# A change to a kernel

A Trainium2 kernel in raw Bass for eight cores. Each change is traced through the code before it is run; then its result is given, and at the end why.

## The inputs

From the reference program:

~~~python
kernel_name = 'mk_sandwich_d1_jaxref_2048_8c7254'
def setup_inputs(seed: int = 0):
    np.random.seed(seed)
    _w = jnp.asarray
    def _L0_attn_setup():
        import jax, jax.numpy as jnp
        import numpy as np
        HIDDEN = 2048
        HEADS = 16
        HEAD_DIM = HIDDEN // HEADS
        NEG = -10000000000.0
        key = jax.random.key(seed)
        k1, k2, k3 = jax.random.split(key, 3)
        x = jax.random.normal(k1, (2, 2048, HIDDEN), dtype=jnp.float32)
        w_qkv = jax.random.normal(k2, (HIDDEN, 3 * HIDDEN), dtype=jnp.float32) / np.sqrt(HIDDEN)
        w_out = jax.random.normal(k3, (HIDDEN, HIDDEN), dtype=jnp.float32) / np.sqrt(HIDDEN)
        return {'x': x, 'w_qkv': w_qkv, 'w_out': w_out}
    _L0_attn_in = _L0_attn_setup()
    def _L0_ffn_setup():
        import jax, jax.numpy as jnp
        import numpy as np
        NUM_EXPERTS = 8
        RANK = 16
        TOP_K = 2
        SCALING = 32.0 / RANK
        IN_F = 2048
        OUT_F = 2048
        key = jax.random.key(seed)
        k1, k2, k3, k4, k5 = jax.random.split(key, 5)
        B, T = (4, 2048)
        x = jax.random.normal(k1, (B, T, IN_F), dtype=jnp.float32)
        bound_w = 1.0 / np.sqrt(IN_F)
        weight = jax.random.uniform(k2, (OUT_F, IN_F), jnp.float32, -bound_w, bound_w)
        lora_A = jax.random.uniform(k3, (NUM_EXPERTS, RANK, IN_F), jnp.float32, -bound_w, bound_w)
        lora_B = 0.02 * jax.random.normal(k4, (NUM_EXPERTS, OUT_F, RANK), dtype=jnp.float32)
        router_w = jax.random.uniform(k5, (NUM_EXPERTS, IN_F), jnp.float32, -bound_w, bound_w)
        return {'x': x, 'weight': weight, 'lora_A': lora_A, 'lora_B': lora_B, 'router_w': router_w}
    _L0_ffn_in = _L0_ffn_setup()
    _d = {
        "L0_attn_x": _L0_attn_in["x"],
        "L0_attn_w_qkv": _L0_attn_in["w_qkv"],
        "L0_attn_w_out": _L0_attn_in["w_out"],
        "L0_ffn_weight": _L0_ffn_in["weight"],
        "L0_ffn_lora_A": _L0_ffn_in["lora_A"],
        "L0_ffn_lora_B": _L0_ffn_in["lora_B"],
        "L0_ffn_router_w": _L0_ffn_in["router_w"],
    }
    _x0 = _d["L0_attn_x"]
    _d["L0_attn_x"] = jax.random.normal(jax.random.fold_in(jax.random.key(seed), 1), (8, 2048, 2048), dtype=_x0.dtype)
    del _x0
    return _d
~~~

## The kernel

This version passes the check below. Parts that the changes do not touch are left out, as marked.

~~~python
import numpy as np
import ml_dtypes
import concourse.bass as bass
import concourse.mybir as mybir
from concourse.bass_utils import run_bass_kernel_spmd
from contextlib import ExitStack
F32 = mybir.dt.float32
BF16 = mybir.dt.bfloat16
U8 = mybir.dt.uint8
AF = mybir.ActivationFunctionType
ALU = mybir.AluOpType
S = 2048
D = 2048
H = 16
NT = 16
NCH = 16
NU = 32
EXP_BIAS = -20.0
EPS = 1e-5
QSCALE = float(1.0 / np.sqrt(128.0))
# ... lines 21 to 23 left out
KRING = 6
ATOMS = 24
QBLK = {0: 0, 4: 1}
KBLK = {1: 0, 5: 1}
# ... lines 28 to 30 left out
FIRST = [0]
for _u in range(NU):
    FIRST.append(FIRST[-1] + n_steps(_u))
NSLOT = FIRST[NU]
def slot_of(u, j):
    qb = u % 4
    per = 2 * qb + 2
    a, k = divmod(j, per)
    kinds = [("D0", 4 * qb), ("D1", 4 * qb + 2)]
    pairs = [("P", i) for i in range(0, 4 * qb, 2)]
    seq = pairs[:1] + kinds + pairs[1:]
    return a, seq[k][0], seq[k][1], k == 0, k == per - 1
def tiles_of(kind, i):
    if kind == "P":
        return ((i, 0, 0), (i + 1, 512, 0))
    if kind == "D0":
        return ((i, 0, 0), (i + 1, 512, 1))
    return ((i, 0, 2), (i + 1, 256, 3))
def closes(u, j, m, q):
    per = 2 * (u % 4) + 2
    for k in range(j, j - j % per + per):
        a, kind, i, first, last = slot_of(u, k)
        for n, (key, place, q0) in enumerate(tiles_of(kind, i)):
            for r in range(q0, 4):
# ... lines 55 to 68 stand in the diff
    while g >= FIRST[u + 1]:
        u += 1
    return u, g - FIRST[u]
def masks_before(g):
    n = 0
    for k in range(g):
        u, j = unit_step(k)
        if slot_of(u, j)[1] != "P":
            n += 1
    return n
# ... lines 79 to 86 stand in the diff
        self.mv = nc.alloc_semaphore(kind + "_mv")
        self.ln = nc.alloc_semaphore(kind + "_ln")
        self.rstd = nc.alloc_semaphore(kind + "_rstd")
        self.nmr = nc.alloc_semaphore(kind + "_nmr")
def build_program():
    nc = bass.Bass("TRN2", target_bir_lowering=False,
                   dynamic_dma_scratch_size=16384)
    x_in = nc.dram_tensor("x", [S, D], F32, kind="ExternalInput").ap()
    wqkv = nc.dram_tensor("wqkv", [8, NPIECE, 128, 2048], F32, kind="ExternalInput").ap()
    w_out = nc.dram_tensor("w_out", [D, D], F32, kind="ExternalInput").ap()
    weightT = nc.dram_tensor("weightT", [D, D], F32, kind="ExternalInput").ap()
    at_in = nc.dram_tensor("at", [128, NCH * 136], F32, kind="ExternalInput").ap()
    bflat_in = nc.dram_tensor("bflat", [128, D], F32, kind="ExternalInput").ap()
    x2_d = nc.dram_tensor("x2_d", [S, D], F32, kind="Internal").ap()
    out = nc.dram_tensor("out", [S, D], F32, kind="ExternalOutput").ap()
# ... lines 102 to 105 left out
        np.eye(128, dtype=ml_dtypes.bfloat16).view(np.uint8),
        np.triu(np.ones((128, 128))).astype(ml_dtypes.bfloat16).view(np.uint8),
        cvals.view(np.uint8)], axis=1)
# ... lines 109 to 117 stand in the diff
    ld_sat = sem("ld_sat")
    ld_sbf = sem("ld_sbf")
    ld_xr = [sem("ld_xr0"), sem("ld_xr1")]
# ... lines 121 to 125 left out
    L1, L2, L3, L4 = [LnSems(nc, k) for k in ("ln1", "ln2", "ln3", "ln4")]
    dve_xln = sem("dve_xln")
    act_xln = sem("act_xln")
    pe_xt = sem("pe_xt")
# ... lines 130 to 139 stand in the diff
    act_exp = sem("act_exp")
    dve_mask = sem("dve_mask")
    pe_av = sem("pe_av")
    dve_rcp = sem("dve_rcp")
    dve_att = sem("dve_att")
# ... lines 145 to 160 left out
    def at(name, shape, dtype, offset):
        return nc.alloc_sbuf_tensor_at(name, shape, dtype, offset=base + offset)
    XT = at("XT", [128, 32768], BF16, 0)
    AT = at("AT", [128, 32768], BF16, 65536)
    WR = at("WR", [128, 8 * 2048], BF16, 131072)
    KR = at("KR", [128, 2 * KRING * 512], BF16, 163840)
    VR = at("VR", [128, KRING * 4 * 258], BF16, 176128)
    QR = at("QR", [128, 2 * 2 * 512], BF16, 188512)
    EX = at("EX", [128, ERING * 1024], BF16, 192608)
    AS = at("AS", [128, 4 * 512], BF16, 202848)
# ... lines 171 to 173 left out
    srcp = at("srcp", [128, 8], F32, 212608)
# ... lines 175 to 177 left out
    sat = at("sat", [128, NCH * 136], BF16, 184320)
# ... lines 179 to 189 left out
    with ExitStack() as ph:
        P_s = ph.enter_context(nc.psum_tensor("P_s", [128, 2048], F32))
        P_O = ph.enter_context(nc.psum_tensor("P_O", [128, 1024], F32))
        P_j = ph.enter_context(nc.psum_tensor("P_j", [128, 1024], F32))
# ... lines 194 to 197 left out
    with ExitStack() as ph:
        P_f1 = ph.enter_context(nc.psum_tensor("P_f1", [128, 1024], F32))
        P_f2 = ph.enter_context(nc.psum_tensor("P_f2", [128, 1024], F32))
        P_x = ph.enter_context(nc.psum_tensor("P_x", [128, 512], F32))
        P_u = ph.enter_context(nc.psum_tensor("P_u", [128, 512], F32))
        P_f0 = ph.enter_context(nc.psum_tensor("P_f0", [128, 1024], F32))
    sid = cbuf[:, 0:256].bitcast(BF16)
    stri = cbuf[:, 256:512].bitcast(BF16)
    scon = cbuf[:, 512:544].bitcast(F32)
    EBIAS = scon[:, 0:1]
    EPSC = scon[:, 1:2]
    xT4 = XT[:].rearrange("p (q c f) -> p q c f", q=4, c=16)
# ... lines 210 to 232 left out
    def x_slot(t):
        k = t % 4 if 4 <= t < 8 else 4 + t % 4
        return xio[:, 2048 * k:2048 * k + 2048]
    def xln(t):
        if t < 12:
            return XT[:, 24576 + 2048 * (t % 4):24576 + 2048 * (t % 4) + 2048]
        return WR[:, 2048 * (6 + t % 2):2048 * (6 + t % 2) + 2048]
    def piece(p, k):
        s = (NPIECE * p + k) % WRING
        return WR[:, 2048 * s:2048 * s + 2048]
    def kt(u, a, i):
        r = (4 * (u // 4) + i // 4) % KRING
        o = (a * KRING + r) * 512 + 128 * (i % 4)
        return KR[:, o:o + 128]
    def vt(u, a, i):
        r = (4 * (u // 4) + i // 4) % KRING
        o = (r * 4 + i % 4) * 258 + 129 * a
        return VR[:, o:o + 129]
    def qt(u, a, o):
        c = ((u % 2) * 2 + a) * 512
        return QR[:, c + o:c + 512]
    def ex(g):
        return EX[:, 1024 * (g % ERING):1024 * (g % ERING) + 1024]
    def o_acc(k):
        o = 512 * (k // 2) + 129 * (k % 2)
        return P_O[:, o:o + 129]
    def o_view(first, inner):
        whole = P_O[:]
# ... lines 261 to 272 stand in the diff
        s.dma_start(out=cbuf[:], in_=consts_t.ap()).then_inc(ld_c, 16)
        def load_x(t):
            if t >= 8:
# ... lines 276 to 302 stand in the diff
                s.wait_ge(dve_att, n + 1)
                s.dma_start_transpose(out=aT4[:, 4 * (u % 4):4 * (u % 4) + 4, 2 * (u // 4) + a, :],
                                      in_=AS[:, 512 * (n % 4):512 * (n % 4) + 512]
                                      ).then_inc(ld_att[n % 4], 16)
        def load_xr(t):
            if t < 2:
                s.wait_ge(pe_av, NSLOT)
# ... lines 310 to 312 left out
            s.dma_start(out=xr[:, 2048 * (t % 2):2048 * (t % 2) + 2048],
                        in_=x_in[128 * t:128 * t + 128, :]).then_inc(ld_xr[t % 2], 16)
        load_xr(0)
        load_xr(1)
        for t in range(NT):
# ... lines 318 to 323 left out
            if t + 2 < NT:
# ... lines 325 to 331 left out
        s.wait_ge(act_xln2, NT)
        s.wait_ge(pe_o, 2 * NT)
        for t in range(3):
            load_x2(t)
        for t in range(NT - 1):
            s.wait_ge(dve_out, t + 1)
            s.dma_start(out=out[128 * t:128 * t + 128, :], in_=x2_slot(t)).then_inc(st_out[t % 4], 16)
            if t + 3 < NT:
                load_x2(t + 3)
        t = NT - 1
        for f in range(4):
            s.wait_ge(dve_out, NT + f)
# ... lines 344 to 348 left out
    def pool_program(g):
        def load_w(p, k):
            s = (NPIECE * p + k) % WRING
            g.dma_start(out=piece(p, k), in_=wqkv[p, k],
                        max_dma_last_dim=2048).then_inc(ld_w[s], 16)
        def load_wo(c, n, k):
            for i in range(n):
                g.dma_start(out=wo_chunk(c + i), in_=w_out[128 * (c + i):128 * (c + i) + 128, :],
                            max_dma_last_dim=2048).then_inc(ld_wo[k], 16)
        def load_wt(c, n, k):
# ... lines 359 to 371 stand in the diff
                    g.wait_ge(pe_pb, blk(4 * (p - 1) + 3, (0, 1, 3, 3)[k - 2]))
                load_w(p, k)
            if p == 1:
                g.dma_start(out=sbf[:], in_=bflat_in, max_dma_last_dim=2048).then_inc(ld_sbf, 16)
        g.wait_ge(pe_pb, blk(27, 5))
        load_wo(12, 2, 3)
        for q in range(3):
            g.wait_ge(pe_pb, blk(28 + q, 5))
            load_wo(4 * q, 4, q)
        g.wait_ge(pe_pb, blk(31, 5))
        load_wo(14, 2, 4)
        load_wt(0, 8, 0)
        g.wait_ge(pe_av, NSLOT)
        g.wait_ge(dve_att, 2 * NU)
        for k in range(4):
            g.wait_ge(ld_att[k], 16 * 16)
# ... lines 388 to 391 left out
    def vec_bn(v, L, n, srcs, k):
        for i, src in enumerate(srcs):
            ins = v.bn_stats(st(k, 6 * i, 6), src)
        ins.then_inc(L.bn, 1)
        v.wait_ge(L.bn, n + 1)
        v.bn_aggr(st(k, 24, 2), st(k, 0, 24)).then_inc(L.mv, 1)
    def vec_nmr(v, L, n, k):
        v.wait_ge(L.rstd, n + 1)
        v.tensor_scalar(st(k, 28), st(k, 24), st(k, 27), -1.0, ALU.mult, ALU.mult).then_inc(L.nmr, 1)
# ... lines 401 to 407 stand in the diff
        def tile_norm(t):
# ... lines 409 to 417 stand in the diff
        def tile_copy(t):
# ... lines 419 to 438 stand in the diff
        tile_copy(0)
        tile_norm(1)
        tile_stats(2)
        tile_copy(1)
        tile_norm(2)
        tile_stats(3)
        tile_copy(2)
        tile_norm(3)
        tile_copy(3)
        tile_stats(4)
        tile_norm(4)
        tile_stats(5)
        tile_norm(5)
        tile_copy(4)
        tile_stats(6)
# ... lines 454 to 522 stand in the diff
        att_copy(2 * NU - 1, NSLOT - 1)
        for t in range(NT):
            k = t % 2
# ... lines 526 to 530 left out
            for i in range(2):
                c = 2048 * k + 1024 * i
                ins = v.scalar_tensor_tensor(xr[:, c:c + 1024], hv[i], st(k, 27), xr[:, c:c + 1024],
                                             ALU.mult, ALU.add)
            ins.then_inc(dve_x2, 1)
# ... lines 536 to 538 left out
        def route(t):
# ... lines 540 to 544 left out
            v.tensor_scalar(snm[:, 0:1], stop8[:, 0:1], -1.0, None, ALU.mult).then_inc(dve_r, 1)
# ... lines 546 to 548 left out
            v.tensor_tensor(sw8[:], se8[:], ssel[:], ALU.mult).then_inc(dve_r, 1)
# ... lines 550 to 552 left out
            v.reciprocal(snm[:, 2:3], snm[:, 1:2]).then_inc(dve_r, 1)
            v.wait_ge(dve_r, 7 * t + 6)
            v.tensor_scalar(sw8[:], sw8[:], snm[:, 2:3], 2.0, ALU.mult, ALU.mult).then_inc(dve_r, 1)
# ... lines 556 to 559 left out
            wb = bass.AP(w.tensor, w.offset, [list(w.ap[0]), [1, 8], [0, 16]])
            v.tensor_tensor(su[:].rearrange("p (e r) -> p e r", r=16),
                            ax.rearrange("p (e r) -> p e r", r=16), wb, ALU.mult).then_inc(dve_u, 1)
# ... lines 563 to 568 left out
        def ff_stats(t, f):
            v.wait_ge(pe_q, 4 * t + f + 1)
            ins = v.bn_stats(st(t % 2, 6 * f, 6), ff_bank(t, f))
            if f == 3:
                ins.then_inc(L4.bn, 1)
                v.wait_ge(L4.bn, t + 1)
                v.bn_aggr(st(t % 2, 24, 2), st(t % 2, 0, 24)).then_inc(L4.mv, 1)
# ... lines 576 to 581 left out
        v.wait_ge(pe_av, NSLOT)
# ... lines 583 to 586 left out
        for t in range(NT):
# ... lines 588 to 590 left out
            if 1 <= t < NT - 1:
# ... lines 592 to 594 left out
            if 1 <= t < NT - 1:
                u_copy(t + 1)
            ff_stats(t, 3)
        t = NT - 1
        for f in range(4):
            v.wait_ge(act_x2s, f + 1)
            x2q = x2_slot(t)[:, 512 * f:512 * f + 512]
            v.scalar_tensor_tensor(x2q, ff_bank(t, f), st(t % 2, 27), x2q,
                                   ALU.mult, ALU.add).then_inc(dve_out, 1)
    def act_rstd(a, L, n, k):
        a.wait_ge(L.mv, n + 1)
        a.activation(st(k, 26), st(k, 25), AF.Ln, bias=EPSC, scale=1.0).then_inc(L.ln, 1)
        a.wait_ge(L.ln, n + 1)
        a.activation(st(k, 27), st(k, 26), AF.Exp, scale=-0.5).then_inc(L.rstd, 1)
# ... lines 609 to 620 stand in the diff
        def tile_copy(t):
            a.wait_ge(pe_xt, 2 * t + 2)
# ... lines 623 to 668 stand in the diff
            a.wait_ge(pe_s, g + 1)
            if g >= ERING:
# ... lines 671 to 689 stand in the diff
            a.wait_ge(ld_xr[k], 16 * (t // 2 + 1))
            a.activation(xr[:, 2048 * k:2048 * k + 2048], xr[:, 2048 * k:2048 * k + 2048], AF.Identity,
                         bias=st(k, 28), scale=1.0).then_inc(act_xs, 1)
            act_rstd(a, L3, t, 2 + k)
            if t >= 1:
                a.wait_ge(ld_x2T, 16 * t)
            a.activation(xln2[:], xr[:, 2048 * k:2048 * k + 2048], AF.Identity,
                         bias=st(2 + k, 28), scale=st(2 + k, 27)).then_inc(act_xln2, 1)
        def route(t):
            a.wait_ge(dve_r, 7 * t + 3)
            a.activation(se8[:], P_x[:, 0:8], AF.Exp, bias=snm[:, 0:1],
                         scale=1.0).then_inc(act_e8, 1)
        def ff_norm(t, f):
# ... lines 703 to 705 left out
            a.activation(sff[:, c:c + 512], ff_bank(t, f), AF.Identity, bias=st(t % 2, 28),
                         scale=st(t % 2, 27)).then_inc(act_ff, 1)
        route(0)
        route(1)
        for t in range(NT - 1):
            if 1 <= t:
                route(t + 1)
            act_rstd(a, L4, t, t % 2)
            for f in range(4):
                ff_norm(t, f)
        t = NT - 1
        act_rstd(a, L4, t, t % 2)
        a.wait_ge(ld_x2[t % 4], 16 * (t // 4 + 1))
        for f in range(4):
            x2q = x2_slot(t)[:, 512 * f:512 * f + 512]
# ... lines 721 to 729 stand in the diff
                if c == norm_cut(t) // 128:
                    pe.wait_ge(act_xln, t + 1)
                ins = pe.transpose(xTt[t % 2][:, 128 * c:128 * c + 128],
# ... lines 733 to 799 stand in the diff
                        pe.wait_ge(ld_w[w % WRING], 16 * (w // WRING + 1))
            if b in WPIECE:
                w = piece(p, WPIECE[b])
                for c in range(4 * q, 4 * q + 4):
                    ins = pe.matmul(bank, w[:, 128 * c:128 * c + 128], xT4[:, qb, c, :],
                                    start=(c == 0), stop=(c == 15))
            else:
                t = 2 * (b - 2) + q // 2
                for c in range(8 * (q % 2), 8 * (q % 2) + 8):
                    w = piece(p, 2 + c // 8)
                    ins = pe.matmul(bank[:, 256 * (q // 2):256 * (q // 2) + 256],
                                    xT4[:, qb, c, 128 * t:128 * t + 128],
                                    w[:, 256 * (c % 8):256 * (c % 8) + 256],
# ... lines 813 to 830 stand in the diff
                n = 512 - 128 * q0
                c = 1024 * (g % 2) + place
                ins = pe.matmul(P_s[:, c:c + n], kt(u, a, key), qt(u, a, 128 * q0),
                                start=True, stop=True)
            ins.then_inc(pe_s, 1)
        def values(u, j):
            g = FIRST[u] + j
            a, kind, i, first, last = slot_of(u, j)
            pe.wait_ge(act_exp, g + 1)
            if first and 2 * u + a >= 1:
                pe.wait_ge(dve_att, 2 * u + a)
            if kind != "P":
# ... lines 843 to 852 stand in the diff
                    c = place + 128 * (q - q0)
                    ins = pe.matmul(o_acc(q), e[:, c:c + 128], vt(u, a, key),
                                    start=(first and m == 0 and q % 2 == 0),
                                    stop=closes(u, j, m, q))
            ins.then_inc(pe_av, 1)
        def wait_att(qb):
            for n in (56 + 2 * qb, 57 + 2 * qb):
                pe.wait_ge(ld_att[n % 4], 16 * (n // 4 + 1))
        def out_half(t, h, c0, c1):
            acc = halves(t)[h]
            for c in range(c0, c1):
# ... lines 864 to 866 left out
                for f in range(2):
                    ins = pe.matmul(acc[:, 512 * f:512 * f + 512], aT4[:, t, c, :],
                                    wo_chunk(c)[:, 1024 * h + 512 * f:1024 * h + 512 * f + 512],
                                    start=(c == 0), stop=(c == 15))
            return ins
# ... lines 872 to 902 stand in the diff
                for k in range(ahead):
                    proj(u + 1, k)
                if g + 2 < NSLOT:
                    pe.wait_ge(act_exp, g + 1)
# ... lines 907 to 916 stand in the diff
                    if j == 0:
                        pe.wait_ge(dve_ev, blk(NU - 1, 5))
                        wait_att(0)
                    ins = out_half(0, 0, j, j + 1)
        ins.then_inc(pe_o, 1)
        values(NU - 1, n_steps(NU - 1) - 1)
        out_half(0, 1, 0, 16).then_inc(pe_o, 1)
        pe.wait_ge(dve_att, 2 * NU)
        for t in range(1, NT):
# ... lines 926 to 929 left out
            if t < NT - 1:
                for h in range(2):
                    out_half(t, h, 0, 16).then_inc(pe_o, 1)
            else:
                for c in range(NCH):
                    for h in range(2):
                        ins = out_half(t, h, c, c + 1)
                    if c == 3:
                        ins.then_inc(pe_wofree, 1)
                    elif c == 15:
                        ins.then_inc(pe_o, 2)
        def aux(t):
# ... lines 942 to 944 left out
            for c in range(NCH):
                ins = pe.matmul(P_x[:, 0:136], aT4[:, t, c, :], sat[:, 136 * c:136 * c + 136],
                                start=(c == 0), stop=(c == 15))
            ins.then_inc(pe_aux, 1)
# ... lines 949 to 954 left out
        def turn_u(t):
# ... lines 956 to 958 left out
            pe.transpose(P_u[:, 0:64].bitcast(BF16), su[:], sid).then_inc(pe_u, 1)
# ... lines 960 to 964 left out
        pe.wait_ge(dve_x2, NT - 1)
# ... lines 966 to 970 left out
        pe.wait_ge(dve_x2, NT)
# ... lines 972 to 986 left out
        for t in range(1, NT):
            for f in range(4):
# ... lines 989 to 993 left out
                if f == 0 and 1 <= t < NT - 1:
                    aux(t + 1)
                if f == 2 and 1 <= t < NT - 1:
# ... lines 997 to 1009 left out
def kernel(L0_attn_x, L0_attn_w_qkv, L0_attn_w_out, L0_ffn_weight,
# ... lines 1011 to 1025 left out
    at_a = np.concatenate([
        np.asarray(L0_ffn_router_w, np.float32).T,
        np.asarray(L0_ffn_lora_A, np.float32).reshape(128, D).T], axis=1)
    at_a = np.ascontiguousarray(at_a.reshape(16, 128, 136).transpose(1, 0, 2).reshape(128, 16 * 136))
    bflat_a = np.ascontiguousarray(
        np.asarray(L0_ffn_lora_B, np.float32).transpose(0, 2, 1).reshape(128, D))
# ... lines 1032 to 1041 left out
~~~

## The check

Each version is built for the chip and then run in the instruction-level simulator with its race detector on. The run must end, and the outputs must be finite and agree with the reference within bounds. A version can fail by a data race, a semaphore race, a deadlock, NaN or inf, wrong values, a read of memory that it has not written, or a refusal by the build. The simulator fills memory that was never written with NaN and refuses most reads of bytes that still belong to an earlier tile.

## Change 1, to the kernel above

~~~diff
--- before.py
+++ after.py
@@ -55,14 +55,49 @@
                 if r // 2 == q // 2 and (k, n, r) > (j, m, q):
                     return False
     return True
-LEAD = [("V", 0, 0), ("V", 0, 1), ("V", 0, 2), ("V", 0, 3), ("K", 0, 0), ("Q", 0, 0), ("K", 1, 0), ("Q", 1, 0)]
-LEAD_PIECE = {("Q", 0): 0, ("K", 0): 1, ("Q", 1): 4, ("K", 1): 5}
-NL = len(LEAD)
-PAIRS = [("V", 0, 0), ("K", 0, 0), ("Q", 0, 0), ("K", 1, 0), ("Q", 1, 0),
-         ("K", 0, 1), ("Q", 0, 1), ("V", 0, 1), ("K", 1, 1), ("Q", 1, 1)]
-NPB = len(PAIRS)
+NPT = 8
+CUT = (1024, 1024, 1024, 1024, 512, 512, 512, 512, 512, 512, 512, 512, 512, 512, 512, 512)
+GROUPS = [
+    (0, "V", 0, 0, 1, 0, "A"),
+    (0, "V", 0, 1, 1, 1, "A"),
+    (0, "V", 0, 2, 1, 2, "A"),
+    (0, "V", 0, 3, 1, 0, "A"),
+    (0, "K", 0, 0, 4, 1, "A"),
+    (0, "Q", 0, 0, 4, 2, "A"),
+    (0, "K", 1, 0, 4, 3, "A"),
+    (0, "Q", 1, 0, 4, 0, "A"),
+    (1, "V", 0, 0, 2, 1, "D"),
+    (1, "K", 0, 0, 2, 2, "D"),
+    (1, "Q", 0, 0, 2, 3, "D"),
+    (1, "K", 1, 0, 2, 0, "D"),
+    (1, "Q", 1, 0, 2, 1, "D"),
+    (1, "K", 0, 2, 2, 0, "D"),
+    (1, "Q", 0, 2, 2, 1, "D"),
+    (1, "V", 0, 2, 2, 0, "D"),
+    (1, "K", 1, 2, 2, 1, "D"),
+    (1, "Q", 1, 2, 2, 0, "D"),
+    (2, "V", 0, 0, 2, 1, "D"),
+    (2, "K", 0, 0, 2, 0, "D"),
+    (2, "Q", 0, 0, 2, 1, "D"),
+    (2, "K", 1, 0, 2, 0, "D"),
+    (2, "Q", 1, 0, 2, 1, "D"),
+    (2, "K", 0, 2, 2, 0, "D"),
+    (2, "Q", 0, 2, 2, 1, "D"),
+    (2, "V", 0, 2, 2, 0, "D"),
+    (2, "K", 1, 2, 2, 1, "D"),
+    (2, "Q", 1, 2, 2, 0, "D"),
+]
+PIECE = {("Q", 0): 0, ("K", 0): 1, ("Q", 1): 4, ("K", 1): 5}
+def evacuated(pick):
+    done = {"D": 0, "A": 0}
+    need = {"D": 0, "A": 0}
+    for i, g in enumerate(GROUPS):
+        done[g[6]] += 1
+        if pick(i, g):
+            need[g[6]] = done[g[6]]
+    return need
 def blk(u, b):
-    return 6 * (u - 2) + b + 1
+    return 6 * (u - 3) + b + 1
 WIDTH = {"P": 1024, "D0": 896, "D1": 384}
 def unit_step(g):
     u = 0
@@ -79,8 +114,6 @@
 def atoms_after(u, j):
     g = n_steps(u)
     return range(ATOMS * j // g, ATOMS * (j + 1) // g)
-def pairs_after(j):
-    return (5, 6) if j == 0 else (6 + j,)
 class LnSems:
     def __init__(self, nc, kind):
         self.bn = nc.alloc_semaphore(kind + "_bn")
@@ -109,9 +142,9 @@
     consts_t = nc.inline_tensor(np.ascontiguousarray(cpack), "consts")
     sem = nc.alloc_semaphore
     ld_c = sem("ld_c")
-    ld_x = [sem("ld_x%d" % k) for k in range(8)]
+    ld_x = [sem("ld_x%d" % k) for k in range(NT)]
     ld_w = [sem("ld_w%d" % k) for k in range(WRING)]
-    ld_xT = [sem("ld_xT0"), sem("ld_xT1")]
+    ld_xT = [sem("ld_xT%d" % k) for k in range(NT)]
     ld_att = [sem("ld_att%d" % k) for k in range(4)]
     ld_wo = [sem("ld_wo%d" % k) for k in range(5)]
     ld_wt = [sem("ld_wt%d" % k) for k in range(4)]
@@ -130,10 +163,9 @@
     dve_xt = sem("dve_xt")
     act_xt = sem("act_xt")
     dve_vones = sem("dve_vones")
-    pe_lead = sem("pe_lead")
-    act_lead = sem("act_lead")
-    pe_pair = sem("pe_pair")
-    dve_pair = sem("dve_pair")
+    pe_group = sem("pe_group")
+    act_group = sem("act_group")
+    dve_group = sem("dve_group")
     pe_pb = sem("pe_pb")
     dve_ev = sem("dve_ev")
     pe_s = sem("pe_s")
@@ -261,12 +293,41 @@
         return bass.AP(whole.tensor, whole.offset + first,
                        [list(whole.ap[0]), [512, 2], [129, 2]] + inner)
     def norm_cut(t):
-        return 1024 if t < 4 else 512
-    def lead_bank(l):
-        return (P_j, P_O)[l % 4 // 2][:, 512 * (l % 2):512 * (l % 2) + 512]
+        return CUT[t]
+    def group_bank(i):
+        k = GROUPS[i][5]
+        return (P_j, P_O)[k // 2][:, 512 * (k % 2):512 * (k % 2) + 512]
+    def group_copy(e, i):
+        u, what, h, t, n, _, _ = GROUPS[i]
+        bank = group_bank(i)
+        e.wait_ge(pe_group, i + 1)
+        if what == "V":
+            o = (4 * u + t) * 258
+            out = VR[:, o:o + 258 * n].rearrange("p (k f) -> p k f", f=129)[:, :, 0:128]
+            src = bank[:, 0:256 * n].rearrange("p (k f) -> p k f", f=128)
+        elif what == "K":
+            o = (h * KRING + u) * 512 + 128 * t
+            out = KR[:, o:o + 128 * n]
+            src = bank[:, 0:128 * n]
+        else:
+            out = qt(u, h, 128 * t)[:, 0:128 * n]
+            src = bank[:, 0:128 * n]
+        return out, src, QSCALE if what == "Q" else 1.0
     def ff_bank(t, f):
         n = (4 * t + f) % 6
         return (P_f0, P_f1, P_f2)[n // 2][:, 512 * (n % 2):512 * (n % 2) + 512]
+    def wait_group(e, pick):
+        need = evacuated(pick)
+        if need["D"]:
+            e.wait_ge(dve_group, need["D"])
+        if need["A"]:
+            e.wait_ge(act_group, need["A"])
+    def wait_turned(e, t):
+        if t < NPT:
+            e.wait_ge(dve_xt, t + 1)
+            e.wait_ge(act_xt, t + 1)
+        else:
+            e.wait_ge(ld_xT[t], 16)
     def st(k, i, n=1):
         return sst[:, 32 * k + i:32 * k + i + n]
     def sync_program(s):
@@ -276,27 +337,41 @@
                 f = t - 8 if t < 12 else t - 4
                 s.wait_ge(dve_xln, f + 1)
                 s.wait_ge(act_xln, f + 1)
-            s.dma_start(out=x_slot(t), in_=x_in[128 * t:128 * t + 128, :]).then_inc(ld_x[t % 8], 16)
+            s.dma_start(out=x_slot(t), in_=x_in[128 * t:128 * t + 128, :]).then_inc(ld_x[t], 16)
         def turn_x(t):
             s.wait_ge(dve_xln, t + 1)
             s.wait_ge(act_xln, t + 1)
             if t == 12:
-                s.wait_ge(ld_xT[0], 16 * 2)
-                s.wait_ge(ld_xT[1], 16 * 2)
+                for k in range(NPT, 12):
+                    s.wait_ge(ld_xT[k], 16)
             s.dma_start_transpose(out=xT4[:, t // 4, :, 128 * (t % 4):128 * (t % 4) + 128],
-                                  in_=xln(t)).then_inc(ld_xT[t % 2], 16)
-        for t in range(4):
-            load_x(t)
+                                  in_=xln(t)).then_inc(ld_xT[t], 16)
+        load_x(0)
+        load_x(1)
+        load_x(2)
+        load_x(3)
         s.wait_ge(ld_w[1], 16)
         load_x(4)
         load_x(5)
         s.wait_ge(ld_w[5], 16)
-        for t in range(6, 12):
-            load_x(t)
-        for t in range(8, NT):
-            turn_x(t)
-            if t + 4 < NT:
-                load_x(t + 4)
+        load_x(6)
+        load_x(7)
+        load_x(8)
+        load_x(9)
+        load_x(10)
+        load_x(11)
+        turn_x(8)
+        load_x(12)
+        turn_x(9)
+        load_x(13)
+        turn_x(10)
+        load_x(14)
+        turn_x(11)
+        load_x(15)
+        turn_x(12)
+        turn_x(13)
+        turn_x(14)
+        turn_x(15)
         for u in range(NU):
             for a in range(2):
                 n = 2 * u + a
@@ -359,13 +434,17 @@
             for i in range(n):
                 g.dma_start(out=wt_chunk(c + i), in_=weightT[128 * (c + i):128 * (c + i) + 128, :],
                             max_dma_last_dim=2048).then_inc(ld_wt[k], 16)
-        for k in (2, 3, 1, 0, 5, 4):
-            load_w(0, k)
+        load_w(0, 2)
+        load_w(0, 3)
+        load_w(0, 1)
+        load_w(0, 0)
+        load_w(0, 5)
+        load_w(0, 4)
         for p in range(1, 8):
             for k in range(NPIECE):
                 if p == 1 and k < 2:
-                    g.wait_ge(ld_xT[0], 16 * 4)
-                    g.wait_ge(ld_xT[1], 16 * 4)
+                    for t in range(max(NPT, 12), NT):
+                        g.wait_ge(ld_xT[t], 16)
                 elif k < 2:
                     g.wait_ge(pe_pb, blk(4 * (p - 2) + 3, k + 4))
                 else:
@@ -401,7 +480,7 @@
     def vector_program(v):
         v.memset(VR[:].rearrange("p (k f) -> p k f", f=129)[:, :, 128:129], 1.0).then_inc(dve_vones, 1)
         def tile_stats(t):
-            v.wait_ge(ld_x[t % 8], 16 * (t // 8 + 1))
+            v.wait_ge(ld_x[t], 16)
             if t >= 8:
                 v.wait_ge(act_xln, t - 7)
             vec_bn(v, L1, t, [x_slot(t)[:, 512 * i:512 * i + 512] for i in range(4)], t % 8)
@@ -409,9 +488,11 @@
             vec_nmr(v, L1, t, t % 8)
             v.wait_ge(L1.nmr, t + 1)
             if t >= 14:
-                v.wait_ge(ld_xT[t % 2], 16 * ((t - 8) // 2))
+                v.wait_ge(ld_xT[t - 2], 16)
+            elif 4 <= t < 12 and t - 4 < NPT:
+                v.wait_ge(pe_xt, 2 * (t - 3))
             elif 4 <= t < 12:
-                v.wait_ge(pe_xt, 2 * (t - 3))
+                v.wait_ge(ld_xT[t - 4], 16)
             n = norm_cut(t)
             v.tensor_scalar(xln(t)[:, 0:n], x_slot(t)[:, 0:n],
                             st(t % 8, 27), st(t % 8, 28), ALU.mult, ALU.add).then_inc(dve_xln, 1)
@@ -419,20 +500,47 @@
             v.wait_ge(pe_xt, 2 * t + 1)
             v.tensor_copy(xT4[:, t // 4, 0:8, 128 * (t % 4):128 * (t % 4) + 128],
                           xTt[t % 2][:, 0:1024].rearrange("p (c f) -> p c f", f=128)).then_inc(dve_xt, 1)
-        def pair_copy(i):
-            what, h, r = PAIRS[i]
-            bank = lead_bank(i) if i < 5 else P_j[:, 512 * (i % 2):512 * (i % 2) + 512]
-            v.wait_ge(pe_pair, i + 1)
-            if what == "V":
-                o = (4 + 2 * r) * 258
+        def evac(i):
+            out, src, scale = group_copy(v, i)
+            if GROUPS[i][1] == "Q":
+                v.tensor_scalar(out, src, scale, None, ALU.mult).then_inc(dve_group, 1)
+            else:
+                v.tensor_copy(out, src).then_inc(dve_group, 1)
+        def block_copy(u, b):
+            n = 6 * u + b
+            bank = P_j[:, 512 * (n % 2):512 * (n % 2) + 512]
+            v.wait_ge(pe_pb, blk(u, b))
+            if b in QBLK:
+                v.tensor_scalar(qt(u, QBLK[b], 0), bank, QSCALE, None, ALU.mult).then_inc(dve_ev, 1)
+            elif b in KBLK:
+                o = (KBLK[b] * KRING + u % KRING) * 512
+                v.tensor_copy(KR[:, o:o + 512], bank).then_inc(dve_ev, 1)
+            else:
+                o = ((u % KRING) * 4 + 2 * (b - 2)) * 258
                 v.tensor_copy(VR[:, o:o + 516].rearrange("p (k f) -> p k f", f=129)[:, :, 0:128],
-                              bank.rearrange("p (k f) -> p k f", f=128)).then_inc(dve_pair, 1)
-            elif what == "K":
-                o = (h * KRING + 1) * 512 + 256 * r
-                v.tensor_copy(KR[:, o:o + 256], bank[:, 0:256]).then_inc(dve_pair, 1)
-            else:
-                v.tensor_scalar(qt(1, h, 256 * r)[:, 0:256], bank[:, 0:256], QSCALE, None,
-                                ALU.mult).then_inc(dve_pair, 1)
+                              bank.rearrange("p (k f) -> p k f", f=128)).then_inc(dve_ev, 1)
+        def att_copy(n, g):
+            a = n % 2
+            r = srcp[:, 4 * a:4 * a + 4]
+            v.wait_ge(pe_av, g + 1)
+            v.reciprocal(r.rearrange("p (k f) -> p k f", f=2), o_view(128, [])).then_inc(dve_rcp, 1)
+            v.wait_ge(dve_rcp, n + 1)
+            if n >= 4:
+                v.wait_ge(ld_att[n % 4], 16 * (n // 4))
+            rb = bass.AP(r.tensor, r.offset, [list(r.ap[0]), [2, 2], [1, 2], [0, 128]])
+            v.tensor_tensor(AS[:, 512 * (n % 4):512 * (n % 4) + 512]
+                            .rearrange("p (k m f) -> p k m f", k=2, m=2),
+                            o_view(0, [[1, 128]]), rb, ALU.mult).then_inc(dve_att, 1)
+        def mask(u, j):
+            g = FIRST[u] + j
+            a, kind, i, first, last = slot_of(u, j)
+            e = ex(g)
+            two = e[:, 0:768]
+            diag = bass.AP(two.tensor, two.offset,
+                           [list(two.ap[0]), [tiles_of(kind, i)[1][1], 2], [1, 128]])
+            v.wait_ge(act_exp, g + 1)
+            v.tensor_tensor(diag, diag, stri[:].unsqueeze(1).broadcast_to([128, 2, 128]),
+                            ALU.mult).then_inc(dve_mask, 1)
         tile_stats(0)
         tile_norm(0)
         tile_stats(1)
@@ -454,69 +562,65 @@
         tile_copy(5)
         tile_norm(6)
         tile_stats(7)
-        pair_copy(0)
+        evac(8)
         tile_norm(7)
-        pair_copy(1)
+        evac(9)
         tile_copy(6)
         tile_stats(8)
-        pair_copy(2)
+        evac(10)
         tile_norm(8)
         tile_copy(7)
-        pair_copy(3)
+        evac(11)
         tile_stats(9)
-        pair_copy(4)
+        evac(12)
         tile_norm(9)
-        def block_copy(u, b):
-            n = 6 * u + b
-            bank = P_j[:, 512 * (n % 2):512 * (n % 2) + 512]
-            v.wait_ge(pe_pb, blk(u, b))
-            if b in QBLK:
-                v.tensor_scalar(qt(u, QBLK[b], 0), bank, QSCALE, None, ALU.mult).then_inc(dve_ev, 1)
-            elif b in KBLK:
-                o = (KBLK[b] * KRING + u % KRING) * 512
-                v.tensor_copy(KR[:, o:o + 512], bank).then_inc(dve_ev, 1)
-            else:
-                o = ((u % KRING) * 4 + 2 * (b - 2)) * 258
-                v.tensor_copy(VR[:, o:o + 516].rearrange("p (k f) -> p k f", f=129)[:, :, 0:128],
-                              bank.rearrange("p (k f) -> p k f", f=128)).then_inc(dve_ev, 1)
-            if u == 2 and 1 <= b < 5:
-                tile_norm(12 + b - 1)
-            if u == 2 and b < 4:
-                tile_stats(12 + b)
-        def att_copy(n, g):
-            a = n % 2
-            r = srcp[:, 4 * a:4 * a + 4]
-            v.wait_ge(pe_av, g + 1)
-            v.reciprocal(r.rearrange("p (k f) -> p k f", f=2), o_view(128, [])).then_inc(dve_rcp, 1)
-            v.wait_ge(dve_rcp, n + 1)
-            if n >= 4:
-                v.wait_ge(ld_att[n % 4], 16 * (n // 4))
-            rb = bass.AP(r.tensor, r.offset, [list(r.ap[0]), [2, 2], [1, 2], [0, 128]])
-            v.tensor_tensor(AS[:, 512 * (n % 4):512 * (n % 4) + 512]
-                            .rearrange("p (k m f) -> p k m f", k=2, m=2),
-                            o_view(0, [[1, 128]]), rb, ALU.mult).then_inc(dve_att, 1)
-        for u in range(NU):
+        mask(0, 0)
+        tile_stats(10)
+        evac(13)
+        mask(0, 1)
+        tile_norm(10)
+        evac(14)
+        att_copy(0, 1)
+        tile_stats(11)
+        mask(0, 2)
+        evac(15)
+        tile_norm(11)
+        mask(0, 3)
+        evac(16)
+        att_copy(1, 3)
+        evac(17)
+        tile_stats(12)
+        mask(1, 1)
+        evac(18)
+        tile_norm(12)
+        mask(1, 2)
+        evac(19)
+        tile_stats(13)
+        evac(20)
+        tile_norm(13)
+        att_copy(2, 7)
+        mask(1, 5)
+        evac(21)
+        tile_stats(14)
+        mask(1, 6)
+        evac(22)
+        tile_norm(14)
+        tile_stats(15)
+        evac(23)
+        evac(24)
+        tile_norm(15)
+        evac(25)
+        evac(26)
+        evac(27)
+        for u in range(2, NU):
             for j in range(n_steps(u)):
                 g = FIRST[u] + j
                 a, kind, i, first, last = slot_of(u, j)
                 if kind != "P":
-                    e = ex(g)
-                    two = e[:, 0:768]
-                    diag = bass.AP(two.tensor, two.offset,
-                                   [list(two.ap[0]), [tiles_of(kind, i)[1][1], 2], [1, 128]])
-                    v.wait_ge(act_exp, g + 1)
-                    v.tensor_tensor(diag, diag, stri[:].unsqueeze(1).broadcast_to([128, 2, 128]),
-                                    ALU.mult).then_inc(dve_mask, 1)
+                    mask(u, j)
                 if first and g >= 1:
                     att_copy(2 * u + a - 1, g - 1)
-                if u == 0:
-                    if j < 2:
-                        tile_stats(10 + j)
-                    for i in pairs_after(j):
-                        pair_copy(i)
-                    if 1 <= j < 3:
-                        tile_norm(9 + j)
-                elif u + 1 < NU:
+                if u + 1 < NU:
                     for k in atoms_after(u, j):
                         if k % 4 == 3:
                             block_copy(u + 1, k // 4)
@@ -609,12 +713,15 @@
         a.wait_ge(L.nmr, n + 1)
     def scalar_program(a):
         a.wait_ge(ld_c, 16)
+        a.activation(st(7, 31), EPSC, AF.Ln, bias=EPSC, scale=1.0)
         def tile_norm(t):
-            act_rstd(a, L1, t, t % 8)
+            a.wait_ge(L1.nmr, t + 1)
             if t >= 14:
-                a.wait_ge(ld_xT[t % 2], 16 * ((t - 8) // 2))
+                a.wait_ge(ld_xT[t - 2], 16)
+            elif 4 <= t < 12 and t - 4 < NPT:
+                a.wait_ge(pe_xt, 2 * (t - 3))
             elif 4 <= t < 12:
-                a.wait_ge(pe_xt, 2 * (t - 3))
+                a.wait_ge(ld_xT[t - 4], 16)
             n = norm_cut(t)
             a.activation(xln(t)[:, n:2048], x_slot(t)[:, n:2048], AF.Identity,
                          bias=st(t % 8, 28), scale=st(t % 8, 27)).then_inc(act_xln, 1)
@@ -623,46 +730,14 @@
             a.activation(xT4[:, t // 4, 8:16, 128 * (t % 4):128 * (t % 4) + 128],
                          xTt[t % 2][:, 1024:2048].rearrange("p (c f) -> p c f", f=128),
                          AF.Copy).then_inc(act_xt, 1)
-        def lead_copy(l):
-            what, h, t = LEAD[l]
-            a.wait_ge(pe_lead, l + 1)
-            bank = lead_bank(l)
-            if what == "V":
-                o = t * 258
-                a.activation(VR[:, o:o + 258].rearrange("p (k f) -> p k f", f=129)[:, :, 0:128],
-                             bank[:, 0:256].rearrange("p (k f) -> p k f", f=128),
-                             AF.Copy).then_inc(act_lead, 1)
-            elif what == "K":
-                o = h * KRING * 512
-                a.activation(KR[:, o:o + 512], bank, AF.Copy).then_inc(act_lead, 1)
-            else:
-                a.activation(qt(0, h, 0), bank, AF.Copy, scale=QSCALE).then_inc(act_lead, 1)
-        tile_norm(0)
-        tile_copy(0)
-        tile_norm(1)
-        tile_copy(1)
-        tile_norm(2)
-        lead_copy(0)
-        tile_copy(2)
-        tile_norm(3)
-        lead_copy(1)
-        tile_copy(3)
-        lead_copy(2)
-        tile_norm(4)
-        lead_copy(3)
-        lead_copy(4)
-        tile_norm(5)
-        lead_copy(5)
-        tile_copy(4)
-        lead_copy(6)
-        tile_copy(5)
-        tile_norm(6)
-        lead_copy(7)
-        tile_norm(7)
-        tile_copy(6)
-        tile_norm(8)
-        tile_copy(7)
-        tile_norm(9)
+        def root(t):
+            a.wait_ge(L1.mv, t + 1)
+            a.activation(st(t % 8, 26), st(t % 8, 25), AF.Ln, bias=EPSC, scale=1.0).then_inc(L1.ln, 1)
+            a.wait_ge(L1.ln, t + 1)
+            a.activation(st(t % 8, 27), st(t % 8, 26), AF.Exp, scale=-0.5).then_inc(L1.rstd, 1)
+        def evac(i):
+            out, src, scale = group_copy(a, i)
+            a.activation(out, src, AF.Copy, scale=scale).then_inc(act_group, 1)
         def exp(u, j):
             g = FIRST[u] + j
             w = WIDTH[slot_of(u, j)[1]]
@@ -671,19 +746,73 @@
                 a.wait_ge(pe_av, g - ERING + 1)
             a.activation(ex(g)[:, 0:w], P_s[:, 1024 * (g % 2):1024 * (g % 2) + w], AF.Exp,
                          bias=EBIAS, scale=1.0).then_inc(act_exp, 1)
+        root(0)
+        tile_norm(0)
+        tile_copy(0)
+        root(1)
+        tile_norm(1)
+        tile_copy(1)
+        root(2)
+        tile_norm(2)
+        evac(0)
+        tile_copy(2)
+        root(3)
+        tile_norm(3)
+        evac(1)
+        tile_copy(3)
+        evac(2)
+        evac(3)
+        root(4)
+        tile_norm(4)
+        evac(4)
+        root(5)
+        tile_norm(5)
+        evac(5)
+        tile_copy(4)
+        evac(6)
+        tile_copy(5)
+        root(6)
+        tile_norm(6)
+        evac(7)
+        root(7)
+        tile_norm(7)
+        tile_copy(6)
+        root(8)
+        tile_norm(8)
+        tile_copy(7)
         exp(0, 0)
         exp(0, 1)
-        for u in range(NU):
+        root(9)
+        tile_norm(9)
+        exp(0, 2)
+        root(10)
+        tile_norm(10)
+        exp(0, 3)
+        root(11)
+        tile_norm(11)
+        exp(1, 0)
+        exp(1, 1)
+        root(12)
+        exp(1, 2)
+        tile_norm(12)
+        exp(1, 3)
+        root(13)
+        exp(1, 4)
+        tile_norm(13)
+        exp(1, 5)
+        root(14)
+        exp(1, 6)
+        tile_norm(14)
+        exp(1, 7)
+        root(15)
+        exp(2, 0)
+        tile_norm(15)
+        exp(2, 1)
+        for u in range(2, NU):
             for j in range(n_steps(u)):
                 g = FIRST[u] + j + 2
                 if g < NSLOT:
                     exp(*unit_step(g))
-                if u == 0 and j < 2:
-                    tile_norm(10 + j)
-                if u == 1:
-                    for k in atoms_after(u, j):
-                        if k % 4 == 3 and k // 4 < 4:
-                            tile_norm(12 + k // 4)
         for t in range(NT):
             k = t % 2
             act_rstd(a, L2, t, k)
@@ -721,9 +850,11 @@
             a.activation(x2q, x2q, AF.Identity, bias=st(t % 2, 28), scale=1.0).then_inc(act_x2s, 1)
     def tensor_program(pe):
         pe.wait_ge(ld_c, 16)
-        def turn(t):
+        def turn(t, after_slot=None):
             pe.wait_ge(dve_xln, t + 1)
-            if t >= 2:
+            if after_slot is not None:
+                pe.wait_ge(act_exp, after_slot + 1)
+            elif t >= 2:
                 pe.wait_ge(dve_xt, t - 1)
                 pe.wait_ge(act_xt, t - 1)
             for c in range(NCH):
@@ -733,67 +864,42 @@
                                    xln(t)[:, 128 * c:128 * c + 128], sid)
                 if c % 8 == 7:
                     ins.then_inc(pe_xt, 1)
-        def lead(l):
-            what, h, t = LEAD[l]
-            bank = lead_bank(l)
-            if l >= 4:
-                pe.wait_ge(act_lead, l - 3)
-            n = t + 1 if what == "V" else 4
-            pe.wait_ge(dve_xt, n)
-            pe.wait_ge(act_xt, n)
+        def group(i):
+            u, what, h, t, n, k, _ = GROUPS[i]
+            bank = group_bank(i)
+            wait_group(pe, lambda j, g: j < i and g[5] == k)
+            for m in range(n):
+                wait_turned(pe, 4 * u + t + m)
             if what == "V":
-                for c in range(NCH):
-                    if c % 8 == 0:
-                        pe.wait_ge(ld_w[2 + c // 8], 16)
-                    ins = pe.matmul(bank[:, 0:256], xT4[:, 0, c, 128 * t:128 * t + 128],
-                                    piece(0, 2 + c // 8)[:, 256 * (c % 8):256 * (c % 8) + 256],
-                                    start=(c == 0), stop=(c == 15))
-            else:
-                k = LEAD_PIECE[(what, h)]
-                pe.wait_ge(ld_w[k], 16)
-                for c in range(NCH):
-                    ins = pe.matmul(bank, piece(0, k)[:, 128 * c:128 * c + 128], xT4[:, 0, c, :],
-                                    start=(c == 0), stop=(c == 15))
-            ins.then_inc(pe_lead, 1)
-        def pair(i):
-            what, h, r = PAIRS[i]
-            if i < 5:
-                bank = lead_bank(i)
-                pe.wait_ge(act_lead, min(i + 5, NL))
-                if i == 4:
-                    pe.wait_ge(dve_pair, 1)
-            else:
-                bank = P_j[:, 512 * (i % 2):512 * (i % 2) + 512]
-                pe.wait_ge(dve_pair, i - 1)
-            pe.wait_ge(dve_xt, 6 + 2 * r)
-            pe.wait_ge(act_xt, 6 + 2 * r)
-            if what == "V":
-                for m in range(2):
-                    t = 2 * r + m
+                for m in range(n):
                     for c in range(NCH):
-                        ins = pe.matmul(bank[:, 256 * m:256 * m + 256], xT4[:, 1, c, 128 * t:128 * t + 128],
+                        if c % 8 == 0:
+                            pe.wait_ge(ld_w[2 + c // 8], 16)
+                        ins = pe.matmul(bank[:, 256 * m:256 * m + 256],
+                                        xT4[:, u, c, 128 * (t + m):128 * (t + m) + 128],
                                         piece(0, 2 + c // 8)[:, 256 * (c % 8):256 * (c % 8) + 256],
                                         start=(c == 0), stop=(c == 15))
             else:
-                w = piece(0, LEAD_PIECE[(what, h)])
+                p = PIECE[(what, h)]
+                pe.wait_ge(ld_w[p], 16)
                 for c in range(NCH):
-                    ins = pe.matmul(bank[:, 0:256], w[:, 128 * c:128 * c + 128],
-                                    xT4[:, 1, c, 256 * r:256 * r + 256],
+                    ins = pe.matmul(bank[:, 0:128 * n], piece(0, p)[:, 128 * c:128 * c + 128],
+                                    xT4[:, u, c, 128 * t:128 * t + 128 * n],
                                     start=(c == 0), stop=(c == 15))
-            ins.then_inc(pe_pair, 1)
+            ins.then_inc(pe_group, 1)
         def proj(u, k):
             p, qb = divmod(u, 4)
             b, q = divmod(k, 4)
             n = 6 * u + b
             bank = P_j[:, 512 * (n % 2):512 * (n % 2) + 512]
             if q == 0:
-                if u == 2 and b < 2:
-                    pe.wait_ge(dve_pair, NPB)
+                if u == 3 and b < 2:
+                    wait_group(pe, lambda j, g: True)
                 else:
                     pe.wait_ge(dve_ev, blk(u, b) - 2)
-                if 2 <= u < 4 and b == 0:
-                    pe.wait_ge(ld_xT[0], 16 * 2 * (u - 1))
-                    pe.wait_ge(ld_xT[1], 16 * 2 * (u - 1))
+                if u == 3 and b == 0:
+                    for t in range(12, NT):
+                        wait_turned(pe, t)
                 if qb == 0:
                     for i in ((WPIECE[b],) if b in WPIECE else (2, 3)):
                         w = NPIECE * p + i
@@ -813,18 +919,17 @@
                                     start=(c == 0), stop=(c == 15))
             if q == 3:
                 ins.then_inc(pe_pb, 1)
-        def scores(u, j):
+        def scores(u, j, after_tile=None):
             g = FIRST[u] + j
             a, kind, i, first, last = slot_of(u, j)
             if first:
-                if u == 0:
-                    pe.wait_ge(act_lead, NL)
-                    pe.wait_ge(dve_xt, 8)
-                    pe.wait_ge(act_xt, 8)
-                elif u == 1:
-                    pe.wait_ge(dve_pair, 7 if a == 0 else 10)
+                if u < 3:
+                    wait_group(pe, lambda i, x: x[0] == u and x[2] == a and x[1] != "V")
                 else:
                     pe.wait_ge(dve_ev, blk(u, 1 if a == 0 else 5))
+            if after_tile is not None:
+                pe.wait_ge(dve_xt, after_tile + 1)
+                pe.wait_ge(act_xt, after_tile + 1)
             if g >= 2:
                 pe.wait_ge(act_exp, g - 1)
             for key, place, q0 in tiles_of(kind, i):
@@ -843,10 +948,12 @@
                 pe.wait_ge(dve_mask, masks_before(g + 1))
                 if u == 0:
                     pe.wait_ge(dve_vones, 1)
-                elif u == 1:
-                    pe.wait_ge(dve_pair, 8)
+                if u < 3:
+                    wait_group(pe, lambda i, x: x[0] == u and x[1] == "V")
                 else:
                     pe.wait_ge(dve_ev, blk(u, 3))
+            if g == 0:
+                wait_group(pe, lambda i, x: x[5] >= 2)
             e = ex(g)
             for m, (key, place, q0) in enumerate(tiles_of(kind, i)):
                 for q in range(q0, 4):
@@ -872,31 +979,79 @@
         def warm(n):
             for i in range(n):
                 pe.matmul(P_O[:, 896:1024], sid, stri, start=True, stop=True)
+        def warm(n):
+            for i in range(n):
+                pe.matmul(P_O[:, 896:1024], sid, stri, start=True, stop=True)
         warm(56)
         turn(0)
+        warm(4)
         turn(1)
-        lead(0)
+        warm(6)
+        group(0)
+        warm(4)
         turn(2)
-        lead(1)
+        group(1)
+        warm(4)
         turn(3)
-        lead(2)
-        lead(3)
-        lead(4)
-        lead(5)
+        warm(4)
+        group(2)
+        warm(4)
+        group(3)
+        warm(4)
+        group(4)
+        group(5)
         turn(4)
-        lead(6)
+        group(6)
         turn(5)
-        lead(7)
-        pair(0)
-        pair(1)
+        group(7)
+        group(8)
+        group(9)
         turn(6)
-        pair(2)
-        pair(3)
+        group(10)
+        group(11)
         turn(7)
-        pair(4)
-        scores(0, 0)
-        scores(0, 1)
-        for u in range(NU):
+        group(12)
+        scores(0, 0, after_tile=6)
+        scores(0, 1, after_tile=7)
+        group(13)
+        scores(0, 2)
+        values(0, 0)
+        group(14)
+        scores(0, 3)
+        values(0, 1)
+        group(15)
+        scores(1, 0)
+        values(0, 2)
+        group(16)
+        scores(1, 1)
+        values(0, 3)
+        group(17)
+        scores(1, 2)
+        values(1, 0)
+        group(18)
+        scores(1, 3)
+        values(1, 1)
+        group(19)
+        scores(1, 4)
+        values(1, 2)
+        group(20)
+        scores(1, 5)
+        values(1, 3)
+        group(21)
+        scores(1, 6)
+        values(1, 4)
+        group(22)
+        scores(1, 7)
+        values(1, 5)
+        group(23)
+        group(24)
+        scores(2, 0)
+        values(1, 6)
+        group(25)
+        group(26)
+        scores(2, 1)
+        group(27)
+        for u in range(2, NU):
             for j in range(n_steps(u)):
                 g = FIRST[u] + j
                 ahead = 1 if u >= 1 and u % 4 == 0 and j == 0 else 0
@@ -907,10 +1062,7 @@
                     scores(*unit_step(g + 2))
                 if g >= 1:
                     values(*unit_step(g - 1))
-                if u == 0:
-                    for i in pairs_after(j):
-                        pair(i)
-                elif u + 1 < NU:
+                if u + 1 < NU:
                     for k in atoms_after(u, j)[ahead:]:
                         proj(u + 1, k)
                 else:
~~~

### Trace

1. The hunks in order.
 - The tables `LEAD`/`PAIRS` become `GROUPS` (28 rows: unit, kind, head, tile, count, bank, evacuating engine). `blk` starts at unit 3.
 - `pairs_after` goes.
 - `ld_x` and `ld_xT` get one semaphore per tile. `pe_group/act_group/dve_group` replace four semaphores.
 - New helpers: `group_bank`, `group_copy`, `wait_group`, `wait_turned`.
 - The sync and pool loops are unrolled, with new transpose waits.
 - The DVE gets `evac`, `mask` and a hand-written order up to unit 2.
 - ACT splits `act_rstd` into `root` and `tile_norm`, adds one `Ln` into `st(7, 31)`, and gets a hand-written order.
 - PE gets `group`, new waits in `proj/scores/values`, extra `warm` calls and a hand-written order.

2. Group numbering. Rows 0-7 are unit 0 (A), 8-17 unit 1 (D), 18-27 unit 2 (D). ACT runs `evac` 0..7 in order and DVE 8..27 in order, so the counts from `evacuated` match the increments. Totals are A=8, D=20.

3. PSUM banks of the groups. Is any bank rewritten before its copy? `wait_group(pe, lambda j, g: j < i and g[5] == k)` covers every earlier row of that bank: group 5 (bank 2) waits A≥3; group 9 (bank 2) A≥6; group 12 (bank 1) A≥5 and D≥1; group 13 (bank 0) A≥8 and D≥4; group 27 (bank 0) D≥18, the copy of 25. Closed for P_j and P_O.

4. `warm` writes `P_O[:, 896:1024]`, bank 3 of the group numbering. Its last call precedes group 4, and bank 3 first holds group 6. Copies of group 2 read bank 2. No engine reads bank 3 while `warm` runs. The Trainium skill says matmuls start and complete in program order, so `warm` before group 6 is settled.

5. P_O handover to values. `if g == 0: wait_group(pe, lambda i, x: x[5] >= 2)` picks rows 2, 5, 6, 9, 10: A≥7, D≥3. No later row has a bank of 2 or more. Closed.

6. Transposes and scores. The definition of `xTt` is left out. P_s, P_O and P_j fill all eight banks, so `xTt` must sit inside one of them, with P_s the evident place. Tile 6 has parity 0 and `scores(0, 0, after_tile=6)` writes columns 0.. ; tile 7 has parity 1 and `scores(0, 1, after_tile=7)` writes columns 1024.. . With the halves in that order, dve_xt and act_xt ≥7 and ≥8 close both.

7. Row contents. V with n=1: `VR[:, o:o+258]` gives 2 blocks of 129 against `bank[:, 0:256]`. With n=2, 516 against 512. K goes to `(h*KRING+u)*512+128*t`, which is `kt` for ring slot u. Q goes to `qt(u, h, 128*t)[:, 0:128*n]`, in bounds. Every DVE copy has one PSUM input and a bf16 SBUF output.

8. Does `evac(20)` overwrite queries of unit 0 in the same QR slot? It waits pe_group≥21; group 20 follows all `scores(0, *)` on PE, which completes in order. Unit 3's query blocks use unit 1's slot; `proj(3, *)` runs after `scores(1, 7)`. Closed.

9. Scores and values operands. `scores(1, 0)` needs rows 9, 10, 13, 14: D≥7. `scores(1, 4)` needs 11, 12, 16, 17: D≥10. `scores(2, 0)` needs 19, 20, 23, 24: D≥17. Values of unit 1 on diagonal steps need rows 8 and 15: D≥8. Step 0 of units 1 and 2 is a P step whose K and V belong to earlier units, waited for already on PE.

10. x and xln. Tile 8 reloads slot 4 after xln counts ≥1, tile 12 after ≥9. `xln(8)` waits pe_xt≥10, which is tile 4 turned. `xln(14)` waits ld_xT[12]. `turn_x(12)` writes the q=3 part of XT that holds xln 8-11, after waiting ld_xT 8..11. Pool loads slots 6 and 7 after ld_xT 12..15. The AT region receives attention output only after `turn_x(15)`, which waits both xln counts at 16. Per-tile semaphores also fit the DMA rule in the Trainium skill that a shared semaphore can fill early from the next transfer.

11. Weight slots. `blk(3, 0)`=1, so `load_w(1, 2)` into slot 0 waits for `proj(3)` block 0, the last user of that piece; k=3 waits block 1 and k=4, 5 wait block 3. `proj(3, 0)` waits A≥8 and D≥20; block 2 waits `blk(3,2)-2`=1 in dve_ev. Closed.

12. Deadlock, early part. Does DVE `evac(8)` before `norm(7)` stall? Group 8 needs tiles 4 and 5, copied before it on both engines. `root(7)` follows `evac(7)` on ACT, and group 7 precedes group 8. `norm(9)` on DVE needs `root(9)`, behind `exp(0,0)` and `exp(0,1)`; those need `scores` after tiles 6 and 7 and group 12. DVE has done copy 7 and `evac(12)` comes before `norm(9)`. Closed.

13. Middle. `att_copy(0, 1)` needs values(0,1), hence `mask(0,1)`, already issued. `norm(10)` needs `root(10)` behind `exp(0,2)`, whose scores follow group 13, waiting on `evac(11)`. `att_copy(1, 3)` needs `mask(0,3)`, earlier. `att_copy(2, 7)` needs values(1,3), behind groups 18-20 whose bank waits are D copies 16-18, all earlier. Group 18 needs ld_xT 8, 9, whose norms are earlier.

14. Late part. `mask(1, 6)` needs `exp(1, 6)`, behind `root(14)`; `tile_stats(14)` precedes that mask. `norm(14)` waits ld_xT[12], satisfied by norm 12. ACT `root(15)` follows `exp(1,7)`, with `scores(1,7)` before group 23. `exp(2, 0)` needs `scores(2, 0)`, hence `evac(24)`, which precedes `norm(15)` on DVE and needs only `evac(22)`. ACT `tile_norm(15)` after it waits nmr from DVE, which needs only `root(15)`. No cycle.

15. Seam with the loop. Before it PE has issued scores through (2,1), g=13, and values through (1,6), g=10. At u=2, j=0, g=12 it issues scores g=14 and values g=11. DVE issues `att_copy(3, 11)`, and ACT continues at g=14. Masks for unit 1 are j=1, 2, 5, 6, the D0 and D1 steps; `masks_before` agrees. Nothing is skipped or repeated.

16. ACT statistics. `root` waits `L1.ln` between `Ln` and `Exp`; `tile_norm` waits nmr, which DVE increments after rstd. So the ACT read of `st(...,27)` is ordered through DVE. The added `Ln` writes `st(7, 31)`; the printed statistics use columns 0-28, so nothing meets it; its input is a constant after `ld_c`. The size of `sst` is left out; index 255 ends eight blocks of 32.

17. Weighing. No printed line gives a fault. The riskiest new access is `scores(0, 0)` writing the P_s half released by tile 6 while tile 7 is still being copied, closed by the `after_tile` waits on dve_xt and act_xt. What remains is the unseen `xTt` layout and unseen uses of removed names. The forecast is a pass.

Verdict before the run: it passes the check (chance of passing: 88 in 100).

### Result

The version passed the check.

## Why change 1 passed

A near version failed with a data race:

~~~text
PsumBankConflict: PSUM bank conflict (core 0): Activation READ(P_O) and the earlier PE WRITE(P_O) both use PSUM bank 5, partitions 0-31, and nothing orders them: the earlier instruction is PE instruction #214 and engine Activation is only synchronized with PE instructions through #210.
Prior Instruction I-4435 :  PE Matmult out=[dt.float32@P_O_set+896:[[1024, 128], [1, 128]]] in=[dt.bfloat16@cbuf_52_set+128:[[272, 128], [1, 128]], dt.bfloat16@cbuf_52_set:[[272, 128], [1, 128]]] start_tensor_calc=True stop_tensor_calc=True tile_size=(128, 128) tile_position=(0, 0) 
[cut]
~~~

From that version to this one:

~~~diff
--- before.py
+++ after.py
@@ -62,29 +62,29 @@
     (0, "V", 0, 1, 1, 1, "A"),
     (0, "V", 0, 2, 1, 2, "A"),
-    (0, "V", 0, 3, 1, 3, "A"),
-    (0, "K", 0, 0, 4, 0, "A"),
-    (0, "Q", 0, 0, 4, 1, "A"),
-    (0, "K", 1, 0, 4, 2, "A"),
-    (0, "Q", 1, 0, 4, 3, "A"),
-    (1, "V", 0, 0, 2, 0, "D"),
-    (1, "K", 0, 0, 2, 1, "D"),
-    (1, "Q", 0, 0, 2, 2, "D"),
-    (1, "K", 1, 0, 2, 3, "D"),
-    (1, "Q", 1, 0, 2, 0, "D"),
-    (1, "K", 0, 2, 2, 1, "D"),
-    (1, "Q", 0, 2, 2, 0, "D"),
-    (1, "V", 0, 2, 2, 1, "D"),
-    (1, "K", 1, 2, 2, 0, "D"),
-    (1, "Q", 1, 2, 2, 1, "D"),
-    (2, "V", 0, 0, 2, 0, "D"),
-    (2, "K", 0, 0, 2, 1, "D"),
-    (2, "Q", 0, 0, 2, 0, "D"),
-    (2, "K", 1, 0, 2, 1, "D"),
-    (2, "Q", 1, 0, 2, 0, "D"),
-    (2, "K", 0, 2, 2, 1, "D"),
-    (2, "Q", 0, 2, 2, 0, "D"),
-    (2, "V", 0, 2, 2, 1, "D"),
-    (2, "K", 1, 2, 2, 0, "D"),
-    (2, "Q", 1, 2, 2, 1, "D"),
+    (0, "V", 0, 3, 1, 0, "A"),
+    (0, "K", 0, 0, 4, 1, "A"),
+    (0, "Q", 0, 0, 4, 2, "A"),
+    (0, "K", 1, 0, 4, 3, "A"),
+    (0, "Q", 1, 0, 4, 0, "A"),
+    (1, "V", 0, 0, 2, 1, "D"),
+    (1, "K", 0, 0, 2, 2, "D"),
+    (1, "Q", 0, 0, 2, 3, "D"),
+    (1, "K", 1, 0, 2, 0, "D"),
+    (1, "Q", 1, 0, 2, 1, "D"),
+    (1, "K", 0, 2, 2, 0, "D"),
+    (1, "Q", 0, 2, 2, 1, "D"),
+    (1, "V", 0, 2, 2, 0, "D"),
+    (1, "K", 1, 2, 2, 1, "D"),
+    (1, "Q", 1, 2, 2, 0, "D"),
+    (2, "V", 0, 0, 2, 1, "D"),
+    (2, "K", 0, 0, 2, 0, "D"),
+    (2, "Q", 0, 0, 2, 1, "D"),
+    (2, "K", 1, 0, 2, 0, "D"),
+    (2, "Q", 1, 0, 2, 1, "D"),
+    (2, "K", 0, 2, 2, 0, "D"),
+    (2, "Q", 0, 2, 2, 1, "D"),
+    (2, "V", 0, 2, 2, 0, "D"),
+    (2, "K", 1, 2, 2, 1, "D"),
+    (2, "Q", 1, 2, 2, 0, "D"),
 ]
 PIECE = {("Q", 0): 0, ("K", 0): 1, ("Q", 1): 4, ("K", 1): 5}
~~~

The schedule could most easily break at the warm-up matmuls. `pe.matmul(P_O[:, 896:1024], sid, stri, ...)` always writes the second half of `P_O`, which `group_bank` gives to bank number 3. Those writes carry no semaphore and wait for no copy. Here the last `warm(4)` stands before `group(4)`, and bank number 3 is first used by row 6, `(0, "K", 1, 0, 4, 3, "A")`. Row 3 sits in bank 0, so no copy reads the warm bank while `warm` can write it.

The near version had `(0, "V", 0, 3, 1, 3, "A")`. PE issued `group(3)`, then `warm(4)`; ACT's copy waits only `e.wait_ge(pe_group, i + 1)`. Counting PE transposes and matmuls from `warm(56)`, `group(3)` ends at #210 and the next `warm(4)` at #214, the message's two numbers; its output `P_O_set+896` is the warm-up's. The part of the message shown does not name the ACT instruction, but only `evac(3)` fits: it waits for `group(3)`, which ends at #210, and it is the only copy of bank number 3 that ACT makes before its next `pe_group` wait.

The deciding rule comes from the message and the Trainium skill's PSUM page: a PE write and an ACT read of one bank and quadrant must be ordered, even at disjoint columns.

On a chip. No chip run of this version is shown, and a pass in the simulator leaves that open.

The trace in hindsight. The forecast was right. Step 4 decided it: "bank 3 first holds group 6". Step 14 is false in saying `evac(24)` "needs only `evac(22)`": `group(24)` also waits `ld_xT[10]` and `ld_xT[11]` through `wait_turned`, and PE reaches it only after `group(23)`, whose bank needs `evac(21)`, and `values(1, 5)`. These lead back to earlier DVE and sync work, so the no-cycle finding stands. Step 6 guesses the `xTt` layout, and step 10 leans on the left-out `xio` placement. The pass settles both for the simulator. Step 17 ranks the P_s handover as riskiest; the near run shows the warm-up bank was the place that broke.

To carry over. When a change reassigns PSUM banks among projection groups, list every unsynchronised filler matmul by the bank it writes, and check that no copy on another engine can still be reading that bank while the filler is issued.
